# A change to a kernel

A Trainium2 kernel in Tile for eight cores. Each change is traced through the code before it is run; then its result is given, and at the end why.

## The inputs

From the reference program:

~~~python
kernel_name = 'mk_macaron_d1_jaxref_r8_f5131b'
~~~

The reference program's inputs, by name, type and shape, before any split over the cores:

~~~text
L0_attn_hidden_states: bfloat16 [4, 512, 256]
L0_attn_w_qkv: bfloat16 [768, 256]
L0_attn_w_o: bfloat16 [256, 256]
L0_ffn_Wg: bfloat16 [256, 8]
L0_ffn_w1: bfloat16 [8, 256, 1024]
L0_ffn_w2: bfloat16 [8, 1024, 256]
~~~

## The kernel

This version passes the check below. Parts that the changes do not touch are left out, as marked.

~~~python
import ml_dtypes
import numpy as np
import concourse.bass as bass
import concourse.tile as tile
from concourse import mybir
from concourse.libnrt import (
    CoreAddress,
    get_dma_mask_from_physical,
    logical_to_physical_core_id,
)
F32 = mybir.dt.float32
BF = mybir.dt.bfloat16
ALU = mybir.AluOpType
AF = mybir.ActivationFunctionType
AX = mybir.AxisListType
E = 8
NS = 88
TS = 7 * NS
PIECES = [(q, min(128, TS - q)) for q in range(0, TS, 128)] + [(TS, NS)]
CAP = 640.0
NEG = -30000.0
def input_shard_spec():
    return {"L0_attn_hidden_states": (("core_a", "core_b"), None, None)}
# ... lines 24 to 40 left out
    core = np.zeros((8, 128, 44), np.float32)
# ... lines 42 to 58 left out
def _route(arm, rank):
    dst = logical_to_physical_core_id(arm.logical - arm.logical % 8 + rank, arm.node_id_4)
    a = CoreAddress.from_physical(dst)
    return dict(pid=a.pnc, routing_id=a.rid, dma_engine_mask=get_dma_mask_from_physical(arm.pa.phys, dst))
def kernel(tc: tile.TileContext, ins: dict, outs: list) -> None:
# ... lines 64 to 74 left out
    V, S, P, G = nc.vector, nc.scalar, nc.tensor, nc.gpsimd
    from contextlib import ExitStack
    with ExitStack() as st:
# ... lines 78 to 80 left out
        turns = {}
        def bank(ring, shape, dt):
            k = turns[ring] = turns.get(ring, -1) + 1
            return ps.tile(shape, dt, tag=f"A{ring[k % len(ring)]}", bufs=1, name="pA")
        def pA(shape, dt=F32):
            return bank((0, 1, 2, 3, 4, 5), shape, dt)
        pA6 = pA
        def pM(shape, dt=F32):
            return bank((0, 1, 2), shape, dt)
        def pX(shape, dt=F32):
            return bank((3, 4, 5), shape, dt)
        def pC(shape, dt=F32):
            return ps.tile(shape, dt, tag="C", bufs=2, name="pC")
        fin = const.tile([128, 8, 2, 256], BF, name="fin")
        cntR = [const.tile([1, 8, 16], F32, name=f"cntR{i}") for i in range(2)]
        recvT = const.tile([128, 2, 256], BF, name="recvT")
        wB = [const.tile([128, 2048], BF, name=f"wB{e}") for e in range(E)]
# ... lines 98 to 107 left out
        xt = const.tile([128, 2, 256], BF, name="xt")
        nc.sync.dma_start(xt[:, 0, :], x_d[0, bass.ds(h * 128, 128), :])
        nc.sync.dma_start(xt[:, 1, :], x_d[0, bass.ds(384 - h * 128, 128), :])
        tb = const.tile([128, tb_np.shape[1]], BF, name="tb")
        nc.scalar.dma_start(tb[:], tb_d[:, :])
        wg = const.tile([128, 2, E], BF, name="wg")
        nc.scalar.dma_start(wg[:], wg_d[:, :].rearrange("(c p) e -> p c e", p=128))
        ct = const.tile([128, 44], F32, name="ct")
        wA = [const.tile([128, 2048], BF, name=f"wA{e}") for e in range(E)]
        w1 = [[w[e][:, 0:1024].rearrange("p (c f) -> p c f", c=2) for w in (wA, wB)] for e in range(E)]
        w2 = [[w[e][:, 1024:2048].rearrange("p (k d) -> p k d", k=4) for w in (wA, wB)] for e in range(E)]
        wqkv = const.tile([128, 6, 256], BF, name="wqkv")
        wo = const.tile([128, 2, 256], BF, name="wo")
        loads = []
        def load(e):
            loads.append(nc.sync.dma_start(w1[e][0], w1_d[e, :, bass.ds(h * 512, 512)].rearrange("(c p) f -> p c f", p=128)))
            loads.append(nc.sync.dma_start(w2[e][0], w2_d[e, bass.ds(h * 512, 512), :].rearrange("(k p) d -> p k d", p=128)))
# ... lines 125 to 128 left out
        for k in range(6, len(loads)):
            tc.add_manual_dep(
# ... lines 131 to 135 left out
        def load_attention(after):
            for d in (
                nc.sync.dma_start(wqkv[:], wqkv_d[:, :].rearrange("(a p) f -> p a f", p=128)),
                nc.sync.dma_start(wo[:], wo_d[:, :].rearrange("(a p) f -> p a f", p=128)),
            ):
                tc.add_manual_dep(
                    d.ins,
                    after.ins.name,
                    mybir.DependencyInfo(mybir.DependencyClass.Sync, mybir.DependencyReason.DATA),
                    reason="behind the expert weights",
                )
        def send_weights(es):
            for arm in tc.SwitchCoreId([mybir.EngineType.Pool], n=128):
                rt = _route(arm, (arm.logical % 8) ^ 1)
                parts = [(e, k, slice(k * 1024, (k + 1) * 1024)) for e in es for k in range(2)]
                for e, k, R in parts:
                    cc.remote_dma(wB[e][:, R], wA[e][:, R], remote_sem=cc.sems[5 + 8 * k + e], **rt)
                for e, k, R in parts:
                    cc.wait_inc(cc.sems[5 + 8 * k + e], bin(rt["dma_engine_mask"]).count("1"), acquire=[wB[e][:, R]])
# ... lines 155 to 158 left out
        iota4 = const.tile([128, 2, NS, 4], BF, name="iota4")
# ... lines 160 to 164 left out
        eps = const.tile([128, 1], F32, name="eps")
        own_ = const.tile([128, 2, 1], F32, name="own")
# ... lines 167 to 170 left out
        limit = const.tile([1, 1], F32, name="limit")
        V.memset(limit[:], 256.0 - NS)
        onesf = const.tile([1, 128], F32, name="onesf")
        V.memset(onesf[:], 1.0)
        ncs = const.tile([128, E], F32, name="ncs")
# ... lines 176 to 179 left out
        wgc = const.tile([128, 2, E], BF, name="wgc")
        V.scalar_tensor_tensor(wgc[:], ncs[:].unsqueeze(1).to_broadcast([128, 2, E]), 1.0 / 256, wg[:], ALU.mult, ALU.add)
        wogc = const.tile([128, 2, E], BF, name="wogc")
        lgx = const.tile([128, 2, E], F32, name="lgx")
        std1 = const.tile([128, 2], F32, name="std1")
        wqp = const.tile([128, 2, 4, 128], BF, name="wqp")
        wkp = const.tile([128, 2, 4, 128], BF, name="wkp")
        wvT = const.tile([128, 2, 256], BF, name="wvT")
        woT = const.tile([128, 2, 256], BF, name="woT")
        va = const.tile([128, 4, 16, 17], BF, name="va")
        Mp = const.tile([128, 4, 4, 4, 32], BF, name="Mp")
        rep = [const.tile([128, 2, 8], F32, name=f"rep{i}") for i in range(2)]
# ... lines 192 to 197 left out
        def order(first, then):
            tc.add_manual_dep(
                then.ins,
                first.ins.name,
                mybir.DependencyInfo(mybir.DependencyClass.NoSync, mybir.DependencyReason.DATA),
                reason="program order",
            )
        def warm(n, first=None):
            if n:
                pw = pA([128, 512])
                for _ in range(n):
                    m = P.matmul(pw[:], lhsT=wqp[:, 0, 0, :], rhs=wqp[:, 0, :, :], start=True, stop=True)
                    if first is not None:
                        order(first, m)
        def stats():
            mv = wk.tile([128, 2, 2], F32, name="mv")
            rs = wk.tile([128, 2], F32, name="rs")
            def one(t, src):
                stt = wk.tile([128, 6], F32, name="stt")
                V.bn_stats(stt[:], src)
                V.bn_aggr(mv[:, t, :], stt[:])
                S.activation(rs[:, t : t + 1], mv[:, t, 1:2], AF.Ln, bias=eps)
                S.activation(rs[:, t : t + 1], rs[:, t : t + 1], AF.Exp, scale=-0.5)
            return mv, rs, one
        def normalise(t, src, dst, mv, rs):
            return V.tensor_scalar(dst[:, t, :], src[:, t, :], mv[:, t, 0:1], rs[:, t : t + 1], ALU.subtract, ALU.mult)
        def transpose_tile(t, src, dst, copy):
            pt = pA([128, 2, 128], BF)
            for c in range(2):
                P.transpose(pt[:, c, :], src[:, t, c * 128 : (c + 1) * 128], ident)
            copy(dst[:, :, t * 128 : (t + 1) * 128], pt[:])
        def moe_start():
            xT = wk.tile([128, 2, 256], BF, name="xT")
            plg = pC([128, 2, E])
            lg = wk.tile([128, 2, E], F32, name="lg")
            mv, rs, one = stats()
            plast = [None]
            def tile_(t, xb, src):
                transpose_tile(t, xb, xT, S.copy)
                for c in range(2):
                    plast[0] = P.matmul(plg[:, t, :], lhsT=xT[:, c, t * 128 : (t + 1) * 128], rhs=wg[:, c, :], start=c == 0, stop=c == 1)
                one(t, src)
                V.scalar_tensor_tensor(lg[:, t, :], ncs[:], mv[:, t, 0:1], plg[:, t, :], ALU.mult, ALU.add)
            return lg, mv, rs, tile_, plast
        def select(i, lg):
            mx = wk.tile([128, 2, 8], F32, name="mx")
            lgr = wk.tile([128, 2, E], F32, name="lgr")
            un = wk.tile([128, 2, E], BF, name="un")
            def top2():
                V.tensor_copy(rep[i][:, :, 0:2], mx[:, :, 0:2])
                for t in range(2):
                    V.match_replace(lgr[:, t, :], rep[i][:, t, :], lg[:, t, :], -3.0e38)
                return V.tensor_scalar(un[:], lgr[:], -2.9e38, None, ALU.is_gt)
            return mx, un, top2
        def rank(i, start, hot, fill):
            lg, mv, rs, xn, mx, un = start
            pcum = pA([128, 2, E])
            P.matmul(pcum[:, 0, :], lhsT=A0, rhs=un[:, 0, :], start=True, stop=True)
            P.matmul(pcum[:, 1, :], lhsT=A0, rhs=un[:, 1, :], start=True, stop=False)
            P.matmul(pcum[:, 1, :], lhsT=nones, rhs=un[:, 0, :], start=False, stop=True)
            pcnt = pC([1, 3, E])
            P.matmul(pcnt[:, 0:2, :], lhsT=nones[:, 0:1], rhs=un[:], start=True, stop=True)
            for t in range(2):
# ... lines 261 to 263 left out
            rk = wk.tile([128, 2, E], BF, name="rk")
            V.tensor_copy(rk[:], pcum[:])
            cnt = const.tile([1, 16], F32, name=f"cnt{i}")
            S.activation(cnt[:], pcnt[:, 0:2, :].rearrange("p t e -> p (t e)"), AF.Copy, bias=128.0)
            over = const.tile([1, E + 1], F32, name=f"over{i}")
            S.activation(over[:, 0:E], pcnt[:, 2, :], AF.Relu, bias=limit[:], accum_out=over[:, E : E + 1])
            Gh = wk.tile([128, 2, 2, NS, 4], BF, name="Gh", bufs=1)
            for q in range(2):
# ... lines 272 to 281 left out
        def moe(i, finish, hooks, ranked, resid=None):
# ... lines 283 to 286 left out
            W = V if i == 0 else G
            if "sends" in hooks:
                hooks["sends"]()
            xg = wk.tile([128, 2, E, NS], BF, name="xg", bufs=1)
            for q in range(2):
                for c in range(2):
                    pg = pA([128, NS, 4])
                    for t in range(2):
                        P.matmul(pg[:], lhsT=xn[:, t, c * 128 : (c + 1) * 128], rhs=Gh[:, t, q, :, :], start=t == 0, stop=t == 1)
                    if c == 0:
                        S.copy(xg[:, c, q * 4 : q * 4 + 4, :], pg[:].rearrange("p s e -> p e s"))
                    else:
                        V.tensor_copy(xg[:, c, q * 4 : q * 4 + 4, :], pg[:].rearrange("p s e -> p e s"))
            ex = wk.tile([128, 2, E], F32, name="ex")
            sm = wk.tile([128, 2], F32, name="sm")
# ... lines 302 to 304 left out
            gate = wk.tile([128, 2, E], F32, name="gate")
            lpos = wk.tile([128, 2, E], F32, name="lpos")
            gpos = wk.tile([128, 2, E], F32, name="gpos")
            pr = wk.tile([1, 2, E, 16], F32, name="pr")
            def gates():
                order(onehot, V.reciprocal(sm[:], sm[:]))
                W.tensor_tensor(gate[:], ex[:], sm[:].unsqueeze(2).to_broadcast([128, 2, E]), ALU.mult)
                W.tensor_scalar(gate[:], gate[:], 0.5, None, ALU.mult)
                W.tensor_tensor(lpos[:], rk[:], ct[:, 37:39].unsqueeze(2).to_broadcast([128, 2, E]), ALU.add)
                if i:
                    others()
            def others():
                for t in range(2):
                    W.tensor_tensor(
                        pr[:, t, :, :],
                        cntR[i][:].rearrange("o r (t e) -> o e (r t)", e=E),
                        ct[0:1, t * 16 : (t + 1) * 16].unsqueeze(1).to_broadcast([1, E, 16]),
                        ALU.mult,
                    )
            NP = len(PIECES)
            ysb = [wk.tile([128, 256], BF, name=f"ysb{p}", bufs=1) for p in range(NP)]
            GT = wk.tile([128, 2, NP, 128], BF, name="GT", bufs=1)
            yT = wk.tile([128, 2, TS], BF, name="yT", bufs=1)
            hTs = {}
            relu = {}
            def up(e, hf, split=False):
                if hf == 0:
                    hTs[e] = wk.tile([128, 8, NS], BF, name="hT", bufs=3)
                if split:
                    for k in range(2):
                        ph = pA([128, 2, NS])
                        for f in range(2):
                            for c in range(2):
                                P.matmul(ph[:, f, :], lhsT=w1[e][hf][:, c, (k * 2 + f) * 128 : (k * 2 + f + 1) * 128], rhs=xg[:, c, e, :], start=c == 0, stop=c == 1)
                        dst = hTs[e][:, hf * 4 + k * 2 : hf * 4 + k * 2 + 2, :]
                        if k:
                            S.activation(dst, ph[:], AF.Relu)
                        else:
                            V.tensor_scalar(dst, ph[:], 0.0, None, ALU.max)
                    return
                ph = pA([128, 4, NS])
                for f in range(4):
                    for c in range(2):
                        P.matmul(ph[:, f, :], lhsT=w1[e][hf][:, c, f * 128 : f * 128 + 128], rhs=xg[:, c, e, :], start=c == 0, stop=c == 1)
                if hf == 0:
                    relu[e] = S.activation(hTs[e][:, 0:4, :], ph[:], AF.Relu)
                else:
                    V.tensor_scalar(hTs[e][:, 4:8, :], ph[:], 0.0, None, ALU.max)
            def down(e):
                py = pA([128, 2, NS])
                for c in range(2):
                    for f in range(8):
                        P.matmul(py[:, c, :], lhsT=w2[e][f // 4][:, f % 4, c * 128 : (c + 1) * 128], rhs=hTs[e][:, f, :], start=f == 0, stop=f == 7)
                S.copy(yT[:, :, e * NS : (e + 1) * NS], py[:])
            def turn(p):
                q, n = PIECES[p]
                py = pA([128, 2, 128], BF)
                for c in range(2):
                    P.transpose(py[0:n, c, :], yT[:, c, q : q + n], ident)
                V.tensor_copy(ysb[p][0:n, :], py[0:n, :, :].rearrange("s c d -> s (c d)"))
            yl = [None, None]
            def down_last(e, halves=(0, 1)):
                if halves[0] == 0:
                    yl[:] = [pA([NS, 128]) for _ in range(2)]
                for c in range(2):
                    C = slice(c * 128, (c + 1) * 128)
                    for f in range(halves[0] * 4, halves[-1] * 4 + 4):
                        P.matmul(yl[c][:], lhsT=hTs[e][:, f, :], rhs=w2[e][f // 4][:, f % 4, C], start=f == 0, stop=f == 7)
                    if halves[-1] == 1:
                        (S.copy, V.tensor_copy)[c](ysb[NP - 1][0:NS, C], yl[c][:])
            acc = [None, None]
            Gw = wk.tile([128, 2, E, NS], BF, name="Gw", bufs=1)
            def offsets():
                off = wk.tile([1, 16], F32, name="off")
                V.tensor_reduce(off[:], pr[:].rearrange("o t e k -> o (t e) k"), AX.X, ALU.add)
                return off
            def spread(off):
                poff = pA([128, 2, E])
                P.matmul(poff[:].rearrange("p t e -> p (t e)"), lhsT=onesf[:], rhs=off[:], start=True, stop=True)
                return poff
            def weights(poff):
                V.tensor_tensor(gpos[:], poff[:], lpos[:], ALU.add)
                V.scalar_tensor_tensor(gate[:], gpos[:], CAP, gate[:], ALU.is_lt, ALU.mult)
            def gweights(t, q):
                Q = slice(q * 4, q * 4 + 4)
                W.tensor_tensor(Gw[:, t, Q, :], Gh[:, t, q, :, :].rearrange("p s e -> p e s"), gate[:, t, Q].unsqueeze(2).to_broadcast([128, 4, NS]), ALU.mult)
            def gtrans(t, ps_):
                pgt = pA([128, len(ps_), 128], BF)
                G2 = Gw[:, t, :, :].rearrange("p e s -> p (e s)")
                n = 128 if ps_[-1] < NP - 1 else NS
                for j, p in enumerate(ps_):
                    q = PIECES[p][0]
                    P.transpose(pgt[0:n, j, :], G2[:, q : q + n], ident)
                S.copy(GT[0:n, t, ps_[0] : ps_[-1] + 1, :], pgt[0:n, :, :])
            def combine(p):
                n = PIECES[p][1]
                for t in range(2):
                    if acc[t] is None:
                        acc[t] = pC([128, 256])
                        if resid is not None:
                            P.matmul(acc[t][:], lhsT=ident, rhs=resid[:, t, :], start=True, stop=False)
                    P.matmul(acc[t][:], lhsT=GT[0:n, t, p, :], rhs=ysb[p][0:n, :], start=p == 0 and resid is None, stop=p == NP - 1)
            def overflow():
                with tc.If(flag > 0):
                    xnT = wk.tile([128, 2, 256], BF, name="xnT", bufs=1)
                    for t in range(2):
                        transpose_tile(t, xn, xnT, S.copy)
                    mk = wk.tile([128, 2, E], F32, name="mk", bufs=1)
                    V.tensor_scalar(mk[:], lpos[:], NS - 0.5, None, ALU.is_gt)
                    V.tensor_tensor(mk[:], mk[:], gate[:], ALU.mult)
                    ov = wk.tile([1, E], F32, name="ov", bufs=1)
                    V.scalar_tensor_tensor(ov[:], iota[0][0:1, 0:E], 1.0 / 1024, over[:, 0:E], ALU.mult, ALU.add)
                    om = wk.tile([1, 8], F32, name="om", bufs=1)
                    oi = wk.tile([1, 8], mybir.dt.uint32, name="oi", bufs=1)
                    V.max(om[:], ov[:])
                    V.max_index(oi[:], om[:], ov[:])
                    og = wk.tile([1, E], F32, name="og", bufs=1)
                    oc = wk.tile([1, 1], F32, name="oc", bufs=1)
                    on = wk.tile([1, 1], mybir.dt.int32, name="on", bufs=1)
                    V.tensor_scalar(og[:], over[:, 0:E], 0.5, None, ALU.is_gt)
                    V.tensor_reduce(oc[:], og[:], AX.X, ALU.add)
                    V.tensor_copy(on[:], oc[:])
                    count = nc.values_load(on[:], min_val=0, max_val=E)
                    with tc.For_i(0, count, 1) as k:
# ... lines 429 to 434 left out
                        u1 = wk.tile([128, 2, 1024], BF, name="u1", bufs=1)
                        u2 = wk.tile([128, 8, 256], BF, name="u2", bufs=1)
                        nc.sync.dma_start(u1[:], w1_d[bass.ds(e, 1), :, :].rearrange("o (c p) f -> p (o c) f", p=128))
                        nc.sync.dma_start(u2[:], w2_d[bass.ds(e, 1), :, :].rearrange("o (k p) d -> p (o k) d", p=128))
                        me = wk.tile([128, 2], F32, name="me", bufs=1)
                        V.tensor_copy(me[:].unsqueeze(2), mk[:, :, bass.ds(e, 1)])
                        hO = wk.tile([128, 8, 256], BF, name="hO", bufs=1)
                        for q in range(4):
                            ph = pA([128, 2, 256])
                            for f in range(2):
                                for c in range(2):
                                    P.matmul(ph[:, f, :], lhsT=u1[:, c, (q * 2 + f) * 128 : (q * 2 + f + 1) * 128], rhs=xnT[:, c, :], start=c == 0, stop=c == 1)
                            S.activation(hO[:, q * 2 : q * 2 + 2, :], ph[:], AF.Relu)
                        for t in range(2):
                            py = pA([128, 256])
                            for f in range(8):
                                P.matmul(py[:], lhsT=hO[:, f, t * 128 : (t + 1) * 128], rhs=u2[:, f, :], start=f == 0, stop=f == 7)
                            yO = wk.tile([128, 256], BF, name="yO", bufs=1)
                            S.activation(yO[:], py[:], AF.Copy, scale=me[:, t : t + 1])
                            P.matmul(acc[t][:], lhsT=ident, rhs=yO[:], start=False, stop=True, skip_group_check=True)
            todo = []
            done = [0]
            def turns_(e):
                while done[0] < NP - 1 and PIECES[done[0]][0] + PIECES[done[0]][1] <= e * NS:
                    turn(done[0])
                    todo.append(done[0])
                    done[0] += 1
            def combines(end=NP):
                while todo and todo[0] < end:
                    combine(todo.pop(0))
            if i == 0:
                with tc.manual_schedule(engines={mybir.EngineType.PE, mybir.EngineType.DVE, mybir.EngineType.Activation}):
# ... lines 467 to 501 left out
                    down_last(7, (1,))
            else:
                up(0, 0)
                up(0, 1)
                for e in range(E):
# ... lines 507 to 514 left out
                    if e + 1 < E:
                        down(e)
                    else:
                        down_last(e)
                    if e == 0:
# ... lines 520 to 534 left out
            for t in range(2):
                finish(t, acc[t])
        def attn_weights(js, late=False):
            out_ = []
            for j in js:
                dst = (wqp, wkp, wvT, woT)[j]
                pt = pA([128, 2, 256], BF)
                for c in range(2):
                    for a in range(2):
                        src = wo[:, a, :] if j == 3 else wqkv[:, j * 2 + a, :]
                        P.transpose(pt[:, c, a * 128 : (a + 1) * 128], src[:, c * 128 : (c + 1) * 128], ident)
                def evac(j=j, dst=dst, pt=pt):
                    if j < 2:
                        dv = dst[:].rearrange("p c g (r j) -> p (c g r) j", j=32)[:, :, 0:16]
                        sv = pt[:].rearrange("p c (n j) -> p (c n) j", j=16)
                        if j == 0:
                            S.mul(dv, sv, 0.25)
                        else:
                            S.copy(dv, sv)
                    else:
                        S.copy(dst[:], pt[:])
                if late:
                    out_.append(evac)
                else:
                    evac()
            return out_
        x1 = const.tile([128, 2, 256], F32, name="x1")
        mv1, rs1, one1 = stats()
        acc1 = [None, None]
        def fin1(t, acc):
            acc1[t] = acc
# ... lines 566 to 576 left out
        xn0 = wk.tile([128, 2, 256], BF, name="xn")
        for t in range(2):
            order(sel, normalise(t, xt, xn0, mv0, rs0))
        warm(3, plast0[0])
        ranked0 = rank(0, (lg0, mv0, rs0, xn0, mx0, un0), lambda m: warm(2, m), (lambda: None,) * 2)
        def sends():
            send_weights(range(1, E))
            pool_order.close()
        moe(0, fin1, {"sends": sends, "late": load_attention}, ranked0, xt)
        xn1 = const.tile([128, 2, 256], BF, name="xn1")
        xn1T = const.tile([128, 2, 256], BF, name="xn1T")
        lo, hi = (0, 1), (2, 3)
        def bias(rs_, pool=None):
            pb = {}
            for r in rs_:
                pb[r] = (pool or pA)([128, 4, 128])
                P.matmul(pb[r][:], lhsT=ident, rhs=tri.unsqueeze(1).to_broadcast([128, 4, 128]), start=True, stop=False, skip_group_check=True)
            return pb
        PDA = {mybir.EngineType.PE, mybir.EngineType.DVE, mybir.EngineType.Activation}
        with tc.manual_schedule(engines=PDA):
            for t in range(2):
                one1(t, acc1[t][:])
            evac = attn_weights((0, 1), late=True)
            pw = pA([128, 512])
            def hot(n):
                for _ in range(n):
                    P.matmul(pw[:, 0:256], lhsT=ident, rhs=tb[:, 0:256], start=True, stop=True)
# ... lines 604 to 606 left out
            evac[0]()
            transpose_tile(0, xn1, xn1T, S.copy)
            hot(2)
            evac[1]()
            transpose_tile(1, xn1, xn1T, V.tensor_copy)
            hot(4)
            for t in range(2):
                S.copy(x1[:, t, :], acc1[t][:])
        for arm in tc.SwitchCoreId([mybir.EngineType.Pool], n=128):
            rt = _route(arm, (arm.logical % 8) ^ 1)
            cc.remote_dma(recvT[:], xn1T[:], remote_sem=cc.sems[2], **rt)
            cc.wait_inc(cc.sems[2], bin(rt["dma_engine_mask"]).count("1"), acquire=[recvT[:]])
        qT = const.tile([128, 4, 256], BF, name="qT")
        kT = const.tile([128, 4, 4, 128], BF, name="kT")
        negone = ct[:, 36:37]
        def kproj(half, gg, pA=pA):
            srcT = xn1T if half == 0 else recvT
            pk = pA([128, 2, 256])
            for g2 in range(2):
                for c in range(2):
                    P.matmul(pk[:, g2, :], lhsT=wkp[:, c, gg * 2 + g2, :], rhs=srcT[:, c, :], start=c == 0, stop=c == 1)
            dk = kT[:, gg * 2 : gg * 2 + 2, half * 2 : half * 2 + 2, :].rearrange("p g t k -> p g (t k)")
            if half == 0:
                V.tensor_scalar(dk, pk[:], negone, None, ALU.add)
            else:
                S.activation(dk, pk[:], AF.Identity, bias=negone)
        def vproj(half, pA=pA):
            srcT = xn1T if half == 0 else recvT
            pv = pA([128, 2, 256])
            for t in range(2):
                for c in range(2):
                    P.matmul(pv[:, t, :], lhsT=srcT[:, c, t * 128 : (t + 1) * 128], rhs=wvT[:, c, :], start=c == 0, stop=c == 1)
            S.copy(va[:, half * 2 : half * 2 + 2, :, 0:16], pv[:].rearrange("p t (n j) -> p t n j", j=16))
        def qproj(gg):
            pq = pA([128, 2, 256])
            for g2 in range(2):
                for c in range(2):
                    P.matmul(pq[:, g2, :], lhsT=wqp[:, c, gg * 2 + g2, :], rhs=xn1T[:, c, :], start=c == 0, stop=c == 1)
            S.copy(qT[:, gg * 2 : gg * 2 + 2, :], pq[:])
        with tc.manual_schedule(engines=PDA):
            for gg in range(2):
                kproj(0, gg)
                qproj(gg)
            pb0 = bias(lo, pC)
            attn_weights((2, 3))
        X_, Y_ = slice(0, 128), slice(128, 256)
        mT = const.tile([128, 4, 4], F32, name="mT")
        qV = const.tile([128, 4, 128], BF, name="qV")
        kV = const.tile([128, 4, 128], BF, name="kV")
        vaV = const.tile([128, 16, 17], BF, name="vaV")
        hp = nc.gpsimd.partition_id() % 2
        vK = 3 - hp
        vQ = (1 - hp) * 128
        G.tensor_copy(qV[:], qT[:, :, bass.ds(vQ, 128)])
        def sbank(r, masked, pool=pM):
            if masked:
                return bias((r,), pool)[r]
            return pool([128, 4, 128])
        def run(*jobs, idle=None):
            if idle is not None:
                idle = idle[jobs[0][1] // 2]
            for g in range(4):
                for pb, r, lq, kt_, masked in jobs:
                    R = slice(32 * r, 32 * r + 32)
                    P.matmul(pb[:, g, :], lhsT=lq(R, g), rhs=kt_(R, g), start=not masked, stop=(g == 3) if masked else True, skip_group_check=masked)
                if idle is not None:
                    R = slice(64, 96) if jobs[0][1] < 2 else slice(0, 32)
                    P.matmul(idle.bank[:, 272:400], lhsT=wqp[R, 0, 0, :], rhs=wqp[R, 0, 1, :], start=True, stop=True, skip_group_check=True)
        def top(pb, dst, r):
            V.tensor_reduce(dst(r), pb[:], AX.X, ALU.max)
        def turn_max(n, hot=0, with_=None):
            bank_ = pM([128, 512])
            if with_:
                with_(bank_)
            pm = bank_[:, 0:256].bitcast(BF).rearrange("p (g k) -> p g k", g=4)
            for _ in range(hot):
                P.matmul(bank_[:, 288:512], lhsT=wqp[:, 0, 0, :], rhs=wqp[:, 0, :, :].rearrange("p g r -> p (g r)")[:, 0:224], start=True, stop=True, skip_group_check=True)
            for g in range(4):
                P.transpose(pm[:, g, :], Mp[:, n, g, :, :].rearrange("p r j -> p (r j)"), ident)
            return pm
        def qaug(n, pm, src):
            dst = const.tile([128, 4, 128], BF, name=f"qa{n}")
            V.tensor_tensor(dst[:], pm, src, ALU.add)
            return dst
        def xjob(r, kt_, qa):
            return (pX([128, 4, 128]), r, kt_, lambda R, g: qa[R, g, :], False)
        def expo(job, masked):
            PT = wk.tile([128, 4, 128], BF, name="PT", bufs=12)
            S.activation(PT[:], job[0][:], AF.Exp)
            if masked:
                G.affine_select(PT[:], PT[:], pattern=[[0, 4], [1, 128]], compare_op=ALU.is_ge, fill=0.0, base=0, channel_multiplier=-1)
            return PT
        def pv(o, r, *pts):
            for g in range(4):
                hd = 4 * g + r
                for n, (PT, vr) in enumerate(pts):
                    P.matmul(o.o[:, hd, :], lhsT=PT[:, g, :], rhs=vr(hd), start=n == 0, stop=n == len(pts) - 1)
        class Acc:
            def __init__(self, pool=pC):
                self.bank = pool([128, 512])
                self.o = self.bank[:, 0:272].rearrange("p (n j) -> p n j", j=17)
            def hot(self, n):
                for _ in range(n):
                    P.matmul(self.bank[:, 272:512], lhsT=wqp[:, 0, 0, :], rhs=wqp[:, 0, :, :].rearrange("p g r -> p (g r)")[:, 0:240], start=True, stop=True, skip_group_check=True)
        def kt(n):
            return lambda R, g: kT[R, g, n, :]
        def qt(sl):
            return lambda R, g: qT[R, g, sl]
        def vrow(n):
            return lambda hd: va[:, n, hd, :]
        def mdst(n):
            return lambda r: Mp[:, n, :, r, 16]
        kVf = lambda R, g: kV[R, g, :]
        qVf = lambda R, g: qV[R, g, :]
        mY = lambda r: mT[:, :, r]
        oS = const.tile([128, 2, 272], F32, name="oS")
        oS4 = [oS[:, t, :].rearrange("p (n j) -> p n j", j=17) for t in range(2)]
        oW = const.tile([128, 16, 17], F32, name="oW")
        alV = const.tile([128, 1, 4, 4], F32, name="alV")
        mX = const.tile([128, 4, 4], F32, name="mX")
        al = const.tile([128, 4, 4, 4], F32, name="al")
        ET = mybir.EngineType
        def scaled(eng, dst, src, al_):
            eng.tensor_tensor(dst, src, al_.rearrange("p g r -> p (g r)").unsqueeze(2).to_broadcast([128, 16, 17]), ALU.mult)
        vV = lambda hd: vaV[:, hd, :]
        with tc.manual_schedule(engines={ET.PE, ET.DVE, ET.Activation, ET.Pool}):
            turns[(0, 1, 2, 3, 4, 5)] = 5
            turns[(0, 1, 2)] = turns[(3, 4, 5)] = 2
            run(*[(pb0[r], r, qt(Y_), kt(1), True) for r in lo])
            b1 = {r: sbank(r, True, pA6) for r in hi}
            run(*[(b1[r], r, qt(Y_), kt(1), True) for r in hi])
            b2 = {r: sbank(r, False, pA6) for r in range(4)}
            for rs_ in (lo, hi):
                run(*[(b2[r], r, qt(Y_), kt(0), False) for r in rs_])
            for r in lo:
                top(pb0[r], mdst(1), r)
            for r in hi:
                top(b1[r], mdst(1), r)
            kproj(1, 0, pC)
            kproj(1, 1, pC)
            G.tensor_copy(kV[:].unsqueeze(2), kT[:, :, bass.ds(vK, 1), :])
            bx = {r: sbank(r, True) for r in lo}
            run(*[(bx[r], r, qt(X_), kt(0), True) for r in lo])
            vproj(0, pC)
            vproj(1, pC)
            for r in range(4):
                top(b2[r], mY, r)
            V.tensor_tensor(Mp[:, 1, :, :, 16], Mp[:, 1, :, :, 16], mT[:], ALU.max)
            G.tensor_scalar(std1[:], mv1[:, :, 1], 1e-5, None, ALU.add)
            G.tensor_tensor(std1[:], std1[:], rs1[:], ALU.mult)
            parts = []
            def early(bank_):
                for n in range(2):
                    lx = bank_[:, 256 + n * E : 256 + (n + 1) * E]
                    wx = bank_[:, 256 + (n + 2) * E : 256 + (n + 3) * E]
                    for c in range(2):
                        P.matmul(lx, lhsT=xn1T[:, c, n * 128 : (n + 1) * 128], rhs=wgc[:, c, :], start=c == 0, stop=c == 1, skip_group_check=True)
                    for c in range(2):
                        P.matmul(wx, lhsT=wo[:, c, n * 128 : (n + 1) * 128], rhs=wgc[:, c, :], start=c == 0, stop=c == 1, skip_group_check=True)
                    parts.append((lx, wx))
            pm = turn_max(1, 5, early)
            bx[2] = sbank(2, True)
            top(bx[0], mdst(0), 0)
            qaY = qaug(1, pm, qT[:, :, Y_])
            for n, (lx, wx) in enumerate(parts):
                S.activation(lgx[:, n, :], lx, AF.Copy, scale=std1[:, n : n + 1])
                S.copy(wogc[:, n, :], wx)
            top(bx[1], mdst(0), 1)
            yx, yy, xx, vv, pp = {}, {}, {}, {}, {}
            oY, oX = Acc(), Acc()
            j = {r: xjob(r, kt(0), qaY) for r in lo}
            run(*j.values(), idle=(oY, oX))
            for r in lo:
                yx[r] = expo(j[r], False)
            G.tensor_copy(vaV[:].unsqueeze(1), va[:, bass.ds(vK, 1), :, :])
            oY.hot(1)
            hots = iter((1, 1, 1, 1, 0, 1, 0, 0, 1, 1))
            def step(r, sb, lq, kS, masked, dst, kX, qa, xmask, res):
                jx = xjob(r ^ 1, kX, qa)
                run((sb, r, lq, kS, masked), jx, idle=(oY, oX))
                oY.hot(next(hots))
                res[r ^ 1] = expo(jx, xmask)
                return lambda: top(sb, dst, r)
            for r in hi:
                step(r, bx.get(r) or sbank(r, True), qt(X_), kt(0), True, mdst(0), kt(0), qaY, False, yx)()
            t_ = step(0, sbank(0, False), qVf, kVf, False, mdst(2), kt(1), qaY, True, yy)
            pm = turn_max(0)
            t_()
            qaX = qaug(0, pm, qT[:, :, X_])
            step(1, sbank(1, False), qVf, kVf, False, mdst(2), kt(1), qaY, True, yy)()
            step(2, sbank(2, False), qVf, kVf, False, mdst(2), kt(1), qaY, True, yy)()
            pv(oY, 1, (yx[1], vrow(0)), (yy[1], vrow(1)))
            step(3, sbank(3, False), qVf, kVf, False, mdst(2), kt(1), qaY, True, yy)()
            pv(oY, 0, (yx[0], vrow(0)), (yy[0], vrow(1)))
            t_ = step(0, sbank(0, False), qt(Y_), kt(2), False, mY, kt(0), qaX, True, xx)
            pm = turn_max(2)
            t_()
            qaV = qaug(2, pm, qV[:])
            step(1, sbank(1, False), qt(Y_), kt(2), False, mY, kt(0), qaX, True, xx)()
            pv(oY, 3, (yx[3], vrow(0)), (yy[3], vrow(1)))
            step(2, sbank(2, False), qt(Y_), kt(2), False, mY, kt(0), qaX, True, xx)()
            pv(oY, 2, (yx[2], vrow(0)), (yy[2], vrow(1)))
            step(3, sbank(3, False), qt(Y_), kt(2), False, mY, kt(0), qaX, True, xx)()
            V.tensor_tensor(mT[:], mT[:], Mp[:, 1, :, :, 16], ALU.max)
            V.scalar_tensor_tensor(Mp[:, 3, :, :, 16], Mp[:, 2, :, :, 16], ct[:, 35:36], mT[:], ALU.add, ALU.max)
            def pair(rs_, kX, qa, res, idle, pools=(pX, pX)):
                j = {r: (pool([128, 4, 128]), r, kX, lambda R, g: qa[R, g, :], False) for r, pool in zip(rs_, pools)}
                run(*j.values(), idle=idle)
                for r in rs_:
                    res[r] = expo(j[r], False)
            pair(lo, kVf, qaV, vv, (oY, oX))
            pair(hi, kVf, qaV, vv, (oY, oX), (pX, pM))
            oY.hot(2)
            V.scalar_tensor_tensor(mX[:], Mp[:, 2, :, :, 16], ct[:, 34:35], Mp[:, 0, :, :, 16], ALU.add, ALU.max)
            V.tensor_tensor(al[:, 1, :, :], Mp[:, 1, :, :, 16], Mp[:, 3, :, :, 16], ALU.subtract)
            V.tensor_tensor(al[:, 0, :, :], Mp[:, 0, :, :, 16], mX[:], ALU.subtract)
            V.scalar_tensor_tensor(al[:, 2, :, :], Mp[:, 2, :, :, 16], ct[:, 34:35], mX[:], ALU.add, ALU.subtract)
            V.scalar_tensor_tensor(al[:, 3, :, :], Mp[:, 2, :, :, 16], ct[:, 35:36], Mp[:, 3, :, :, 16], ALU.add, ALU.subtract)
            pm = turn_max(3)
            qaP = qaug(3, pm, qT[:, :, Y_])
            S.activation(al[:], al[:], AF.Exp)
            oV = Acc(pM)
            oP = Acc(pM)
            for r in (1, 0, 3, 2):
                pv(oX, r, (xx[r], vrow(0)))
            for r in lo:
                pv(oV, r, (vv[r], vV))
            pair(lo, kt(2), qaP, pp, None)
            pair(hi, kt(2), qaP, pp, None, (pX, pM))
            for r in hi:
                pv(oV, r, (vv[r], vV))
            oP.hot(4)
            scaled(V, oS4[1], oY.o, al[:, 1, :, :])
            scaled(V, oS4[0], oX.o, al[:, 0, :, :])
            V.tensor_tensor(alV[:, 0, :, :], al[:, 2, :, :], al[:, 3, :, :], ALU.add)
            scaled(V, oW[:], oV.o, alV[:, 0, :, :])
            V.tensor_tensor(
                oS[:, bass.ds(vown, 1), :], oS[:, bass.ds(vown, 1), :], oW[:].rearrange("p n j -> p (n j)").unsqueeze(1), ALU.add
            )
            for r in range(4):
                pv(oP, r, (pp[r], vrow(2)))
                if r < 3:
                    oP.hot(3)
            attn = const.tile([128, 2, 256], BF, name="attn")
            rc = const.tile([128, 2, 16], F32, name="rc")
            attnT = const.tile([128, 2, 256], BF, name="attnT")
            x2 = const.tile([128, 2, 256], F32, name="x2")
            x2b = const.tile([128, 2, 256], BF, name="x2b")
            mv2, rs2, one2 = stats()
            lg2 = wk.tile([128, 2, E], F32, name="lg")
            xn2 = wk.tile([128, 2, 256], BF, name="xn")
            mx2, un2, top2 = select(1, lg2)
            pos, plg = [None, None], [None, None]
            def attend(t):
                V.reciprocal(rc[:, t, :], oS4[t][:, :, 16])
                V.tensor_tensor(
                    attn[:, t, :].rearrange("p (n j) -> p n j", j=16), oS4[t][:, :, 0:16], rc[:, t, :].unsqueeze(2).to_broadcast([128, 16, 16]), ALU.mult
                )
                transpose_tile(t, attn, attnT, S.copy)
            def project(t):
                plg[t] = pC([128, E])
                pos[t] = pA([128, 256])
                for c in range(2):
                    P.matmul(plg[t][:], lhsT=attnT[:, c, t * 128 : (t + 1) * 128], rhs=wogc[:, c, :], start=c == 0, stop=c == 1)
                for c in range(2):
                    m = P.matmul(pos[t][:], lhsT=attnT[:, c, t * 128 : (t + 1) * 128], rhs=woT[:, c, :], start=c == 0, stop=c == 1)
                return m
            def logits2(t):
                V.tensor_tensor(lg2[:, t, :], plg[t][:], lgx[:, t, :], ALU.add)
            def residual(t):
                V.tensor_tensor(x2b[:, t, :], pos[t][:], x1[:, t, :], ALU.add)
                one2(t, x2b[:, t, :])
            turns[(0, 1, 2, 3, 4, 5)] = 2
            idle = pA([128, 512])
            def hot(n):
                for _ in range(n):
                    P.matmul(idle[:, 0:240], lhsT=wqp[:, 0, 0, :], rhs=wqp[:, 0, :, :].rearrange("p g r -> p (g r)")[:, 0:240], start=True, stop=True)
            hot(3)
            attend(0)
            hot(4)
            project(0)
            V.tensor_tensor(oS4[1], oP.o, oS4[1], ALU.add)
            hot(1)
            attend(1)
# ... lines 891 to 896 left out
            V.max(mx2[:, 1, :], lg2[:, 1, :])
            V.tensor_tensor(x2b[:, 1, :], pos[1][:], x1[:, 1, :], ALU.add)
            top2()
            hot(8)
            def fill0():
                one2(1, x2b[:, 1, :])
                normalise(0, x2b, xn2, mv2, rs2)
            ranked2 = rank(1, (lg2, mv2, rs2, xn2, mx2, un2), lambda m: hot(8), (fill0, lambda: normalise(1, x2b, xn2, mv2, rs2)))
        for t in range(2):
            S.copy(x2[:, t, :], pos[t][:])
            G.tensor_tensor(x2[:, t, :], x2[:, t, :], x1[:, t, :], ALU.add)
        G.memset(fin[:, 1:8, :, :], 0.0)
        def fin2(t, acc):
            V.tensor_tensor(fin[:, 0, t, :], acc[:], x2[:, t, :], ALU.add)
            for arm in tc.SwitchCoreId([mybir.EngineType.Pool], n=128):
                r = arm.logical % 8
                if r:
                    cc.remote_dma(fin[:, r, t, :], fin[:, 0, t, :], remote_sem=cc.sems[3 + t], **_route(arm, 0))
                else:
                    tot = 0
                    for q in range(1, 8):
                        src = logical_to_physical_core_id(arm.logical + q, arm.node_id_4)
                        tot += bin(get_dma_mask_from_physical(src, arm.pa.phys)).count("1")
                    cc.wait_inc(cc.sems[3 + t], tot, acquire=[fin[:, :, t, :]])
        moe(1, fin2, {}, ranked2)
        ov = out[:, :, :].rearrange("b (t p) d -> p b t d", p=128)
        for t in range(2):
            with tc.If(pid == 0):
                for hh in range(2):
                    tt = hh if t == 0 else 3 - hh
                    nc.sync.dma_start(ov[:, :, tt, :], fin[:, hh::2, t, :])
~~~

## The check

Each version is built for the chip and then run in the instruction-level simulator with its race detector on. The run must end, and the outputs must be finite and agree with the reference within bounds. A version can fail by a data race, a semaphore race, a deadlock, NaN or inf, wrong values, a read of memory that it has not written, or a refusal by the build. The simulator fills memory that was never written with NaN and refuses most reads of bytes that still belong to an earlier tile. Tile gives a tile its slot at its first write; tiles of one tag take their slots in the order in which the code first writes them, while other ready work may be reordered; a deadlock over slots is found when the kernel is built.

## Change 1, to the kernel above

~~~diff
--- before.py
+++ after.py
@@ -619,17 +619,12 @@
         qT = const.tile([128, 4, 256], BF, name="qT")
         kT = const.tile([128, 4, 4, 128], BF, name="kT")
         negone = ct[:, 36:37]
-        def kproj(half, gg, pA=pA):
-            srcT = xn1T if half == 0 else recvT
-            pk = pA([128, 2, 256])
+        def kproj(gg):
+            pk = pC([128, 2, 256])
             for g2 in range(2):
                 for c in range(2):
-                    P.matmul(pk[:, g2, :], lhsT=wkp[:, c, gg * 2 + g2, :], rhs=srcT[:, c, :], start=c == 0, stop=c == 1)
-            dk = kT[:, gg * 2 : gg * 2 + 2, half * 2 : half * 2 + 2, :].rearrange("p g t k -> p g (t k)")
-            if half == 0:
-                V.tensor_scalar(dk, pk[:], negone, None, ALU.add)
-            else:
-                S.activation(dk, pk[:], AF.Identity, bias=negone)
+                    P.matmul(pk[:, g2, :], lhsT=wkp[:, c, gg * 2 + g2, :], rhs=recvT[:, c, :], start=c == 0, stop=c == 1)
+            S.activation(kT[:, gg * 2 : gg * 2 + 2, 2:4, :].rearrange("p g t k -> p g (t k)"), pk[:], AF.Identity, bias=negone)
         def vproj(half, pA=pA):
             srcT = xn1T if half == 0 else recvT
             pv = pA([128, 2, 256])
@@ -637,18 +632,15 @@
                 for c in range(2):
                     P.matmul(pv[:, t, :], lhsT=srcT[:, c, t * 128 : (t + 1) * 128], rhs=wvT[:, c, :], start=c == 0, stop=c == 1)
             S.copy(va[:, half * 2 : half * 2 + 2, :, 0:16], pv[:].rearrange("p t (n j) -> p t n j", j=16))
-        def qproj(gg):
-            pq = pA([128, 2, 256])
-            for g2 in range(2):
-                for c in range(2):
-                    P.matmul(pq[:, g2, :], lhsT=wqp[:, c, gg * 2 + g2, :], rhs=xn1T[:, c, :], start=c == 0, stop=c == 1)
-            S.copy(qT[:, gg * 2 : gg * 2 + 2, :], pq[:])
         with tc.manual_schedule(engines=PDA):
-            for gg in range(2):
-                kproj(0, gg)
-                qproj(gg)
+            for g in range(4):
+                pk, pq = pA([128, 256]), pA([128, 256])
+                for w, p in ((wkp, pk), (wqp, pq)):
+                    for c in range(2):
+                        P.matmul(p[:], lhsT=w[:, c, g, :], rhs=xn1T[:, c, :], start=c == 0, stop=c == 1)
+                V.tensor_scalar(kT[:, g, 0:2, :].rearrange("p t k -> p (t k)"), pk[:], negone, None, ALU.add)
+                S.copy(qT[:, g, :], pq[:])
             pb0 = bias(lo, pC)
-            attn_weights((2, 3))
         X_, Y_ = slice(0, 128), slice(128, 256)
         mT = const.tile([128, 4, 4], F32, name="mT")
         qV = const.tile([128, 4, 128], BF, name="qV")
@@ -730,9 +722,11 @@
             eng.tensor_tensor(dst, src, al_.rearrange("p g r -> p (g r)").unsqueeze(2).to_broadcast([128, 16, 17]), ALU.mult)
         vV = lambda hd: vaV[:, hd, :]
         with tc.manual_schedule(engines={ET.PE, ET.DVE, ET.Activation, ET.Pool}):
-            turns[(0, 1, 2, 3, 4, 5)] = 5
+            turns[(0, 1, 2, 3, 4, 5)] = 3
             turns[(0, 1, 2)] = turns[(3, 4, 5)] = 2
             run(*[(pb0[r], r, qt(Y_), kt(1), True) for r in lo])
+            attn_weights((2, 3))
+            turns[(0, 1, 2, 3, 4, 5)] = 5
             b1 = {r: sbank(r, True, pA6) for r in hi}
             run(*[(b1[r], r, qt(Y_), kt(1), True) for r in hi])
             b2 = {r: sbank(r, False, pA6) for r in range(4)}
@@ -742,8 +736,8 @@
                 top(pb0[r], mdst(1), r)
             for r in hi:
                 top(b1[r], mdst(1), r)
-            kproj(1, 0, pC)
-            kproj(1, 1, pC)
+            kproj(0)
+            kproj(1)
             G.tensor_copy(kV[:].unsqueeze(2), kT[:, :, bass.ds(vK, 1), :])
             bx = {r: sbank(r, True) for r in lo}
             run(*[(bx[r], r, qt(X_), kt(0), True) for r in lo])
@@ -764,49 +758,51 @@
                     for c in range(2):
                         P.matmul(wx, lhsT=wo[:, c, n * 128 : (n + 1) * 128], rhs=wgc[:, c, :], start=c == 0, stop=c == 1, skip_group_check=True)
                     parts.append((lx, wx))
-            pm = turn_max(1, 5, early)
-            bx[2] = sbank(2, True)
+            bx[2] = sbank(2, True, pC)
+            run((bx[2], 2, qt(X_), kt(0), True))
+            pm = turn_max(1, 2, early)
             top(bx[0], mdst(0), 0)
             qaY = qaug(1, pm, qT[:, :, Y_])
             for n, (lx, wx) in enumerate(parts):
                 S.activation(lgx[:, n, :], lx, AF.Copy, scale=std1[:, n : n + 1])
                 S.copy(wogc[:, n, :], wx)
             top(bx[1], mdst(0), 1)
+            top(bx[2], mdst(0), 2)
             yx, yy, xx, vv, pp = {}, {}, {}, {}, {}
-            oY, oX = Acc(), Acc()
+            oY = Acc()
             j = {r: xjob(r, kt(0), qaY) for r in lo}
-            run(*j.values(), idle=(oY, oX))
+            run(*j.values(), idle=(oY, oY))
             for r in lo:
                 yx[r] = expo(j[r], False)
             G.tensor_copy(vaV[:].unsqueeze(1), va[:, bass.ds(vK, 1), :, :])
             oY.hot(1)
-            hots = iter((1, 1, 1, 1, 0, 1, 0, 0, 1, 1))
+            hots = iter((1, 1, 1, 1, 1, 0, 0, 1, 1))
             def step(r, sb, lq, kS, masked, dst, kX, qa, xmask, res):
                 jx = xjob(r ^ 1, kX, qa)
-                run((sb, r, lq, kS, masked), jx, idle=(oY, oX))
+                run((sb, r, lq, kS, masked), jx, idle=(oY, oY))
                 oY.hot(next(hots))
                 res[r ^ 1] = expo(jx, xmask)
                 return lambda: top(sb, dst, r)
-            for r in hi:
-                step(r, bx.get(r) or sbank(r, True), qt(X_), kt(0), True, mdst(0), kt(0), qaY, False, yx)()
-            t_ = step(0, sbank(0, False), qVf, kVf, False, mdst(2), kt(1), qaY, True, yy)
+            step(3, sbank(3, True), qt(X_), kt(0), True, mdst(0), kt(0), qaY, False, yx)()
+            t_ = step(2, sbank(2, False), qVf, kVf, False, mdst(2), kt(0), qaY, False, yx)
             pm = turn_max(0)
             t_()
             qaX = qaug(0, pm, qT[:, :, X_])
+            step(0, sbank(0, False), qVf, kVf, False, mdst(2), kt(1), qaY, True, yy)()
             step(1, sbank(1, False), qVf, kVf, False, mdst(2), kt(1), qaY, True, yy)()
-            step(2, sbank(2, False), qVf, kVf, False, mdst(2), kt(1), qaY, True, yy)()
+            step(3, sbank(3, False), qVf, kVf, False, mdst(2), kt(1), qaY, True, yy)()
             pv(oY, 1, (yx[1], vrow(0)), (yy[1], vrow(1)))
-            step(3, sbank(3, False), qVf, kVf, False, mdst(2), kt(1), qaY, True, yy)()
-            pv(oY, 0, (yx[0], vrow(0)), (yy[0], vrow(1)))
-            t_ = step(0, sbank(0, False), qt(Y_), kt(2), False, mY, kt(0), qaX, True, xx)
+            t_ = step(2, sbank(2, False), qt(Y_), kt(2), False, mY, kt(1), qaY, True, yy)
             pm = turn_max(2)
             t_()
             qaV = qaug(2, pm, qV[:])
+            pv(oY, 0, (yx[0], vrow(0)), (yy[0], vrow(1)))
+            step(0, sbank(0, False), qt(Y_), kt(2), False, mY, kt(0), qaX, True, xx)()
+            pv(oY, 2, (yx[2], vrow(0)), (yy[2], vrow(1)))
             step(1, sbank(1, False), qt(Y_), kt(2), False, mY, kt(0), qaX, True, xx)()
+            step(3, sbank(3, False), qt(Y_), kt(2), False, mY, kt(0), qaX, True, xx)()
             pv(oY, 3, (yx[3], vrow(0)), (yy[3], vrow(1)))
-            step(2, sbank(2, False), qt(Y_), kt(2), False, mY, kt(0), qaX, True, xx)()
-            pv(oY, 2, (yx[2], vrow(0)), (yy[2], vrow(1)))
-            step(3, sbank(3, False), qt(Y_), kt(2), False, mY, kt(0), qaX, True, xx)()
+            oX = Acc()
             V.tensor_tensor(mT[:], mT[:], Mp[:, 1, :, :, 16], ALU.max)
             V.scalar_tensor_tensor(Mp[:, 3, :, :, 16], Mp[:, 2, :, :, 16], ct[:, 35:36], mT[:], ALU.add, ALU.max)
             def pair(rs_, kX, qa, res, idle, pools=(pX, pX)):
@@ -814,8 +810,12 @@
                 run(*j.values(), idle=idle)
                 for r in rs_:
                     res[r] = expo(j[r], False)
+            jx, jv = xjob(3, kt(0), qaX), (pM([128, 4, 128]), 2, kVf, lambda R, g: qaV[R, g, :], False)
+            run(jx, jv)
+            xx[3] = expo(jx, True)
+            vv[2] = expo(jv, False)
             pair(lo, kVf, qaV, vv, (oY, oX))
-            pair(hi, kVf, qaV, vv, (oY, oX), (pX, pM))
+            pair((3,), kVf, qaV, vv, None, (pM,))
             oY.hot(2)
             V.scalar_tensor_tensor(mX[:], Mp[:, 2, :, :, 16], ct[:, 34:35], Mp[:, 0, :, :, 16], ALU.add, ALU.max)
             V.tensor_tensor(al[:, 1, :, :], Mp[:, 1, :, :, 16], Mp[:, 3, :, :, 16], ALU.subtract)
@@ -827,13 +827,13 @@
             S.activation(al[:], al[:], AF.Exp)
             oV = Acc(pM)
             oP = Acc(pM)
-            for r in (1, 0, 3, 2):
+            for r in (1, 0, 2, 3):
                 pv(oX, r, (xx[r], vrow(0)))
-            for r in lo:
+            for r in (2, 0):
                 pv(oV, r, (vv[r], vV))
             pair(lo, kt(2), qaP, pp, None)
             pair(hi, kt(2), qaP, pp, None, (pX, pM))
-            for r in hi:
+            for r in (1, 3):
                 pv(oV, r, (vv[r], vV))
             oP.hot(4)
             scaled(V, oS4[1], oY.o, al[:, 1, :, :])
~~~

### Trace

1. The hunks in diff order.
 - `kproj` drops `half` and `pA`: it always takes a `pC` bank and `recvT`, and ACT writes `kT[:, 2g.., 2:4, :]`.
 - `qproj` goes. Block two makes eight `pA([128, 256])` tiles, with DVE writing `kT[:, g, 0:2, :]` and ACT writing `qT[:, g, :]`. `attn_weights((2, 3))` leaves this block.
 - Block three sets the six-ring to 3, runs `pb0`, calls `attn_weights((2, 3))`, then sets the ring to 5.
 - The call sites become `kproj(0)` and `kproj(1)`.
 - `bx[2]` moves to tag C with a single-job `run`. `turn_max(1, 2, early)` follows, and `top(bx[2], ...)` is new. `oX` is made later and `idle` is `(oY, oY)`. `hots` has nine entries. The steps are reordered.
 - `xx[3]` and `vv[2]` share one `run`, and `pair((3,), ..., (pM,))` follows.
 - The `pv` orders for `oX` and `oV` change.

2. Block two: shapes. `pk[:]` is [128, 256] and `kT[:, g, 0:2, :]` flattens to 256 contiguous elements. `qT[:, g, :]` is also 256. Each tile holds one closed two-matmul group, so no open group shares a bank. All heads g = 0..3 are written, and `kproj(0)`, `kproj(1)` cover g 0..1 and 2..3 for tiles 2:4. Eight tiles over six banks means the seventh reuses the first. Its reader is the DVE op of g = 0, which PE never has to overtake, so the reuse waits on a read already queued.

3. Block three: do the A4 and A5 transposes upset the ring? With the turn at 3, j = 2 takes A4 and j = 3 takes A5. The reset to 5 gives `b1[2]`=A0, `b1[3]`=A1 and `b2[0..3]`=A2, A3, A4, A5. `b2[2]` and `b2[3]` wait on `S.copy(dst[:], pt[:])`, which ACT holds ahead of everything else in this block. `wvT` is read first in `vproj`, later on PE, and `woT` first in `project`. Both are written under those names before those reads.

4. Tag C has two slots. The order of first writes is `pb0[0]`, `pb0[1]`, kproj, kproj, vproj, vproj, `bx[2]`, `oY`, `oX`, `plg[0]`, `plg[1]`.
 - The kproj tiles wait on `top(pb0[r])`, first on DVE.
 - `bx[2]` waits on the first vproj `S.copy`; `oY`, first written by the idle matmul of `run(*j.values(), idle=(oY, oY))`, can take the other vproj slot.
 - `oX` is first written in `pv(oX, ...)` and needs the slot of `bx[2]`, freed by `top(bx[2], mdst(0), 2)` long before.
 - `plg` follows the `scaled` reads. No reader stands behind a writer that needs its slot.

5. pM ring by hand, starting at A0: `bx[0]` A0, `bx[1]` A1, turn_max(1) A2.
 - step 3 A0 (after `top(bx[0])`), step 2 A1 (after `top(bx[1])`), turn_max(0) A2 (after `qaug(1)` and the `lgx`/`wogc` copies).
 - step 0 A0, step 1 A1 (after `t_()`), step 3 A2 (after `qaX`).
 - step 2 A0, turn_max(2) A1, step 0 A2, step 1 A0, step 3 A1 (after `qaV`).
 - `jv` A2, pair(3) A0, turn_max(3) A1, `oV` A2 (after `vv[2]`), `oP` A0 (after `vv[3]`), last pp A1.
Each earlier reader is emitted before the next writer.

6. pX ring: yx0 A3, yx1 A4, yx2 A5, yx3 A3, yy1 A4, yy0 A5, yy2 A3, yy3 A4, xx1 A5, xx0 A3, xx2 A4, xx3 A5, vv0 A3, vv1 A4, pp0 A5, pp1 A3, pp2 A4. Every reuse waits on an `expo` three tiles back. Afterwards the ring is set to 2: `idle` takes A3 (after pp1), the attend(0) transpose A4, `pos[0]` A5, and the attend(1) transpose A0. That last is the `oP` bank, whose reader `V.tensor_tensor(oS4[1], oP.o, ...)` precedes it. Lines 891 to 896 are not shown.

7. Which result does each step store? `step(r)` stores under `r ^ 1`. step 3 gives yx[2], step 2 yx[3], step 0 yy[1], step 1 yy[0], step 3 yy[2], step 2 yy[3], step 0 xx[1], step 1 xx[0], step 3 xx[2]. `xx[3]` comes from `expo(jx, True)`. `vv` gets 2, then 0 and 1, then 3. The `pv(oY, ...)` order 1, 0, 2, 3 finds each key: yy[0] comes from step 1, yy[2] from the third yy step, yy[3] from the mY step 2. Masks hold too: `kt(0), qaY` is False, `kt(1), qaY` and `kt(0), qaX` are True. Nine steps use nine `hots`, so `next` never runs out.

8. Are the maxima complete before they are turned?
 - `Mp[:, 0]` gets 0, 1, 2 from `bx` and 3 from step 3, whose `top` is called at once; turn_max(0) follows.
 - `Mp[:, 2]` gets 2 from `t_()`, then 0, 1, 3; turn_max(2) follows.
 - `mT` is refilled for 2, 0, 1, 3 before `V.tensor_tensor(mT[:], mT[:], Mp[:, 1, ...])`. Its first contents were already folded into `Mp[:, 1]`.
 - `qaX` first serves the mY step 0; `qaV` first serves `jv`. Both exist by then.

9. PT has 12 slots and 20 tiles. The thirteenth is `vv[2]`. By then all four `pv(oY, ...)` calls are on PE, freeing eight. The peak is four xx and four vv, and pv(oX) precedes the pp pairs. No wait closes on itself.

10. Row tiles in the `oY` bank: `R = slice(64, 96) if jobs[0][1] < 2 else slice(0, 32)` now sends both row tiles into `oY`, where previously the high rows went to `oX`. The Trainium skill's PSUM page says TensorE writes from different row tiles of one tiling mode into one bank and quadrant at the same time raise a collision. Are two such matmuls ever adjacent?
 - lo run (64) to step 3 (0): `oY.hot(1)` and a full-row bias lie between.
 - step 2 to step 0: hot and turn_max. step 1 to step 3: hot.
 - yy step 2 with hot 0 to xx step 0 with hot 0: turn_max(2) and `pv(oY, 0, ...)`, all 128 rows.
 - xx step 1 to step 3: hot. step 3 to `pair(lo, ...)`: hot and `pv(oY, 3, ...)`.
The TensorE page says matmuls start and end in program order and lets tiles overlap on distinct row groups; a 128-row matmul uses all four groups, so it separates the pair. Inside a run the idle rows never equal the job rows, and the banks differ. In the new mixed `run(jx, jv)`, rows 96:128 go to A5 and rows 64:96 to A2, with no idle.

11. Correction of scope for step 10: the idle matmul has `start=True` and clears the bits of the bank of `oY`. An open group there would lose its sum. `pv` closes each head's two matmuls back to back, and no `run` lies inside `pv`. `bx[2]` accumulates bias plus scores alone in its own bank. In turn_max(1), early's columns 256:288 and hot's 288:512 do not meet.

12. `oX` as the second entry of `(oY, oX)` in `pair(lo, ...)`: index `0 // 2` picks `oY`, so `oX` is not touched there. `pv(oX, r, ...)` and `pv(oV, r, ...)` still cover all four r, so `scaled` reads 272 written columns.

13. Weighing: bank rings, C slots, PT slots, keys and masks all close. The riskiest new access is the idle matmul of both row tiles into `oY`; `oY.hot(next(hots))`, with `pv(oY, 0, ...)` where the count is 0, separates them. The forecast is that this version should pass, with a small reserve for row tiles and for the lines left out.

Verdict before the run: it passes the check (chance of passing: 88 in 100).

### Result

The version failed with a data race.

~~~text
concourse.bass_interp.WorkerRaceCondition: Worker process crashed during simulation: 2 (exit code 1), 5 (exit code 1), 6 (exit code 1), 7 (exit code 1), 8 (exit code 1)
Worker 2 raised bass_rust.PsumBankConflict: PSUM bank conflict (core 1): PE WRITE(pC_5421) and the earlier PE WRITE(pC_5421) both use PSUM bank 0, partitions 0-31, and nothing orders them: the earlier instruction is PE instruction #929 and engine PE is only synchronized with PE instructions through #905. PSUM collision: two Tensor Engine matmuls from different row tiles (stationary operands at SBUF partitions 64 and 0, tiling mode 32x128) write the same PSUM bank quadrant (partitions 0-127 and 0-127) without ordering. The PE array runs different row tiles of one tiling mode concurrently; on tr [cut]
Prior Instruction I-5435 :  PE Matmult out=[dt.float32@pC_5421_set+272:[[512, 128], [1, 128]]] in=[dt.bfloat16@wqp_182_set+65664:[[1024, 32], [1, 128]], dt.bfloat16@wqp_182_set+65536:[[1024, 32], [1, 128]]] start_tensor_calc=True stop_tensor_calc=True tile_size=(32, 128) tile_position=(64, 0) ldweights=False  layer=timed_kernel
Current Instruction I-5447 :  PE Matmult out=[dt.float32@pC_5421_set+272:[[512, 128], [1, 128]]] in=[dt.bfloat16@wqp_182_set+128:[[1024, 32], [1, 128]], dt.bfloat16@wqp_182_set:[[1024, 32], [1, 128]]] start_tensor_calc=True stop_tensor_calc=True tile_size=(32, 128) tile_position=(0, 0) ldweights=False  layer=timed_kernel
Prior Instruction Traceback:
File "kernel.py", line 774, in kernel
run(*j.values(), idle=(oY, oY))
File "kernel.py", line 666, in run
P.matmul(idle.bank[:, 272:400], lhsT=wqp[R, 0, 0, :], rhs=wqp[R, 0, 1, :], start=True, stop=True, skip_group_check=True)
~~~

## Trying a fix

The message reports two TensorE writes of columns 272:400 of one tag-C tile. The prior one is the idle matmul of `run(*j.values(), idle=(oY, oY))`, with stationary rows at partition 64. The current one has them at 0, which `run` picks when `jobs[0][1]` is 2 or more: first in `step(3, ...)`. PE is synchronized only through #905, before #929; the rest of the text is cut. `oY.hot(1)` and a bias matmul lie between, but for matmuls of different row tiles of one tiling mode that write one bank and quadrant, queue position is no synchronization to this checker. The change set this off by making `oX` late and replacing it with `oY` in both idle pairs. One bank per idle row tile is a repair. Restoring `oX` there covers every later alternation in `step` and keeps the idle work; the slot of `bx[2]` is free by then.

~~~diff
--- before.py
+++ after.py
@@ -770,7 +770,7 @@
             top(bx[2], mdst(0), 2)
             yx, yy, xx, vv, pp = {}, {}, {}, {}, {}
-            oY = Acc()
+            oY, oX = Acc(), Acc()
             j = {r: xjob(r, kt(0), qaY) for r in lo}
-            run(*j.values(), idle=(oY, oY))
+            run(*j.values(), idle=(oY, oX))
             for r in lo:
                 yx[r] = expo(j[r], False)
@@ -780,5 +780,5 @@
             def step(r, sb, lq, kS, masked, dst, kX, qa, xmask, res):
                 jx = xjob(r ^ 1, kX, qa)
-                run((sb, r, lq, kS, masked), jx, idle=(oY, oY))
+                run((sb, r, lq, kS, masked), jx, idle=(oY, oX))
                 oY.hot(next(hots))
                 res[r ^ 1] = expo(jx, xmask)
@@ -803,5 +803,4 @@
             step(3, sbank(3, False), qt(Y_), kt(2), False, mY, kt(0), qaX, True, xx)()
             pv(oY, 3, (yx[3], vrow(0)), (yy[3], vrow(1)))
-            oX = Acc()
             V.tensor_tensor(mT[:], mT[:], Mp[:, 1, :, :, 16], ALU.max)
             V.scalar_tensor_tensor(Mp[:, 3, :, :, 16], Mp[:, 2, :, :, 16], ct[:, 35:36], mT[:], ALU.add, ALU.max)
~~~

Rows 64:96 now write only `oY` and rows 0:32 only `oX`, so no bank sees both idle row tiles. Tag C has two slots: `oX` is first written in `step(3, ...)` and takes the slot of `bx[2]`, whose reader `top(bx[2], mdst(0), 2)` stands earlier on DVE and needs only earlier PE work. That closes without a cycle. The reserve is for a fault in the reordered steps that the first one hid. Chance of passing: 88 in 100.

The patched version passed the check.

The run confirms that one bank per idle row tile satisfies the check, and that tag C still builds with `oX` early; no chip ran it. The patch cures the fault: the shared bank is gone and the idle matmuls stay. It gives up the late `oX`, whose first write in `step(3, ...)` now waits for `top(bx[2], mdst(0), 2)`. That `step(3, ...)` issued the second matmul is likely, as its traceback is not printed.

## Why change 1 failed

The rule that decides the case comes from the message and from the Trainium skill's PSUM page: matmuls of different row tiles of one tiling mode must not write one bank and quadrant at the same time, and software has to synchronize them. Queue position is not that synchronization.

Before the change `idle=(oY, oX)`, indexed by `jobs[0][1] // 2`, protected these lines: each idle row tile had its own bank. Whether a chip would be harmed with the 128-row matmuls in between is unclear; that was not run.

The trace in hindsight. Step 10 went wrong. It found the right pair, "lo run (64) to step 3 (0)", quoted the right rule, and then closed it with "a 128-row matmul uses all four groups, so it separates the pair". That was an inference from program order and row groups, while the PSUM page asks software for synchronization.

The diff gave the hint, since it removed just the split that the rule calls for. Step 10 noted the lost split but named the rows wrongly: before the change rows 0:32 went to `oX`, while rows 64:96 already wrote `oY`. The other switches that it listed between these rows in `oY` rested on the same inference, and so did step 13 where it says that `oY.hot(next(hots))` and `pv(oY, 0, ...)` separate them. The patched version restores the split and leaves those matmuls as they were.

Step 2 is incomplete: the eighth tile reuses the `pq` bank of g = 0, whose reader is `S.copy` on ACT, not the DVE op. The ring counts of steps 5 and 6 and the place of `vv[2]` as thirteenth PT tile in step 9 recount correctly.

To carry over. When a change merges PSUM tiles that small-row matmuls write, check that no bank and quadrant receives writes from different row tiles of one tiling mode without a wait or an explicit drain between them; a full-row matmul in between did not count for this checker.
